# A change to a kernel

A Trainium2 kernel in Tile for eight cores. Each change is traced through the code before it is run; then its result is given, and at the end why.

## The inputs

From the reference program:

~~~python
kernel_name = 'mk_adj_resnorm_d2_adj_r2_95c6bc'
_drawn_inputs = setup_float32
def setup_float32(seed: int=0):
    np.random.seed(seed)
    _w = jnp.asarray
    def _rec_inputs():
        import jax
        import jax.numpy as jnp
        _gk = jax.random.key(0)
        x = -0.0002928 + 1 * jax.random.normal(jax.random.fold_in(_gk, 1), (2048, 512), jnp.float32)
        _a = jax.random.bernoulli(jax.random.fold_in(_gk, 2), 0.00390625, (2048, 2048))
        _a = jnp.logical_or(_a, jnp.swapaxes(_a, -1, -2))
        _a = jnp.logical_or(_a, jnp.eye(2048, dtype=bool))
        _af = _a.astype(jnp.float32)
        adj = _af
        return (x, adj)
    x, adj = _rec_inputs()
    def _L0_gnn_setup():
        import jax, jax.numpy as jnp
        import numpy as np
        N = 2048
        D_IN = 512
        H = 16
        DH = D_IN // H
        ALPHA = 0.2
        MASK_VAL = -65500.0
        key = jax.random.key(0)
        ks = jax.random.split(key, 7)
        x = jax.random.normal(ks[0], (N, D_IN), dtype=jnp.float32)
        adj = jax.random.randint(ks[1], (N, N), 0, 2).astype(jnp.float32)
        s = 1.0 / np.sqrt(D_IN)
        W_seq = jax.random.normal(ks[2], (D_IN, D_IN), dtype=jnp.float32) * s
        a1 = jax.random.normal(ks[3], (DH,), dtype=jnp.float32) / np.sqrt(DH)
        a2 = jax.random.normal(ks[4], (DH,), dtype=jnp.float32) / np.sqrt(DH)
        W_out = jax.random.normal(ks[5], (D_IN, D_IN), dtype=jnp.float32) * s
        b_out = jax.random.normal(ks[6], (D_IN,), dtype=jnp.float32) * 0.01
        return {'x': x, 'adj': adj, 'W_seq': W_seq, 'a1': a1, 'a2': a2, 'W_out': W_out, 'b_out': b_out}
    _L0_gnn_all = _L0_gnn_setup()
    _L0_gnn_in = {k: v for k, v in _L0_gnn_all.items() if k in ('W_seq', 'a1', 'a2', 'W_out', 'b_out')}
    del _L0_gnn_all
    def _L1_gnn_setup():
        import jax, jax.numpy as jnp
        import numpy as np
        N = 4096
        D = 512
        def adjacent_mat(adj):
            adj = adj + jnp.eye(adj.shape[0], dtype=adj.dtype)
            deg = jnp.sum(adj, axis=1)
            dinv = jnp.where(deg > 0, deg ** (-0.5), 0.0).astype(adj.dtype)
            return dinv[:, None] * adj * dinv[None, :]
        key = jax.random.key(0)
        k1, k2 = jax.random.split(key)
        x = jax.random.normal(k1, (N, D), dtype=jnp.float32)
        Coefficient2 = 1e-08 * jnp.ones((N, N), dtype=jnp.float32)
        A = jax.random.uniform(k2, (N, N), dtype=jnp.float32)
        return {'x': x, 'Coefficient2': Coefficient2, 'A': A}
    _L1_gnn_all = _L1_gnn_setup()
    _L1_gnn_in = {k: v for k, v in _L1_gnn_all.items() if k in ()}
    del _L1_gnn_all
    return {'x': x, 'adj': adj, 'L0_gnn_W_seq': _L0_gnn_in['W_seq'], 'L0_gnn_a1': _L0_gnn_in['a1'], 'L0_gnn_a2': _L0_gnn_in['a2'], 'L0_gnn_W_out': _L0_gnn_in['W_out'], 'L0_gnn_b_out': _L0_gnn_in['b_out']}
def setup_float32(seed=0):
    import zlib
    import numpy as np
    out = dict(_drawn_inputs(seed))
    spreads = {}
    factors = {}
    for name, (base, spread) in spreads.items():
        noise = np.random.default_rng([zlib.crc32(name.encode()), seed]).standard_normal(out[name].shape)
        drawn = base * np.exp(spread * noise) if base else spread * noise
        out[name] = jnp.asarray(drawn.astype(out[name].dtype))
    for name, factor in factors.items():
        out[name] = (out[name] * factor).astype(out[name].dtype)
    return out
def setup_inputs():
    return {k: jnp.asarray(v).astype(jnp.bfloat16) for k, v in setup_float32(0).items()}
~~~

## The kernel

This version passes the check below.

~~~python
from concourse import mybir
import concourse.bass as bass
from concourse.masks import make_identity
A = mybir.AluOpType
AF = mybir.ActivationFunctionType
BF = mybir.dt.bfloat16
F32 = mybir.dt.float32
AX = mybir.AxisListType
N, D, H, DH = 2048, 512, 16, 32
NI = 256
CLAMP = 40.0
LIMIT = 40.0
VW = H * (DH + 1)
VS = VW + 2
VR = VS + 2 * H
PATTERN = ("CBAA", "CBDB")
BIG = 2.0 ** 100
def input_shard_spec():
    return {"x": (("core_a", "core_b", "hbm"), None)}
def kernel(tc, ins, outs):
    nc = tc.nc
    x, adj, W, a1, a2, Wo, bo = (ins[k] for k in (
        "x", "adj", "L0_gnn_W_seq", "L0_gnn_a1", "L0_gnn_a2", "L0_gnn_W_out", "L0_gnn_b_out"))
    out = outs[0]
    with (
        tc.sbuf_pool(name="const", bufs=1) as cp,
        tc.sbuf_pool(name="big", bufs=1) as bp,
        tc.sbuf_pool(name="work", bufs=2) as wp,
        tc.sbuf_pool(name="relu", bufs=3) as rp,
        tc.sbuf_pool(name="R", bufs=6) as Rp,
        tc.sbuf_pool(name="exact", bufs=1) as xp,
        tc.psum_pool(name="pu", bufs=6) as pu,
        tc.psum_pool(name="pacc", bufs=1) as pacc,
    ):
        pm = pu
        Wt = bp.tile([128, 4, 512], BF, name="Wt")
        ab = cp.tile([128, 2, DH], BF, name="ab")
        nc.scalar.dma_start(out=ab[:, 0, :], in_=a1[:].partition_broadcast(128))
        nc.scalar.dma_start(out=ab[:, 1, :], in_=a2[:].partition_broadcast(128))
        nc.sync.dma_start(out=Wt[:], in_=W[:, :].rearrange("(t p) f -> p t f", p=128))
        xI = bp.tile([128, 2, 512], BF, name="xI")
        nc.sync.dma_start(out=xI[:], in_=x[:, :].rearrange("(t p) f -> p t f", p=128))
        pid = nc.sync.partition_id()
        arow = bp.tile([128, 2, N], BF, name="arow")
        for t in range(2):
            nc.sync.dma_start(out=arow[:, t, :], in_=adj[bass.ds(pid * NI + t * 128, 128), :])
        U16 = mybir.dt.uint16
        GT = bp.tile([128, 8, NI], BF, name="GT")
        V = bp.tile([128, 2, 8, VR], U16, name="V")
        Z = bp.tile([128, 2, 8, 512], BF, name="Z")
        Y = bp.tile([128, 2, 8, 512], BF, name="Y")
        O = bp.tile([128, 2, 8, 512], BF, name="O")
        ET = mybir.EngineType
        ENGS = {ET.PE, ET.DVE, ET.Activation, ET.Pool}
        with tc.collective(replica_groups=[list(range(8))], shared_outs=[GT[:], V[:], Z[:], Y[:], O[:]], sems=9) as cc:
            sm = cc.sems
            adjT = bp.tile([128, 16, NI], BF, name="adjT")
            warms = []
            SumT = bp.tile([128, 16, NI], BF, name="SumT")
            acl = bp.tile([128, 16, NI], BF, name="acl")
            def warm(n, out=None, rhs=None):
                if out is None:
                    warms.append(pm.tile([128, 512], F32, tag="m", name=f"warm{len(warms)}"))
                    out = warms[-1][:]
                if rhs is None:
                    rhs = zeros[:, 0:out.shape[1]]
                for _ in range(n):
                    nc.tensor.matmul(out, lhsT=zeros[:, 0:128], rhs=rhs, start=True, stop=True)
            def adj_block(t, tt, eng):
                pt = pm.tile([128, 8, 128], BF, tag="m", name=f"at{t}{tt}")
                for c in range(8):
                    nc.tensor.transpose(pt[:, c, :], arow[:, t, (2 * c + tt) * 128:(2 * c + tt + 1) * 128], ident[:])
                dst = adjT[:].rearrange("p (c two) i -> p two c i", two=2)[:, tt, :, t * 128:(t + 1) * 128]
                return eng(dst, pt[:])
            def sums(j4):
                d = nc.vector.tensor_tensor(out=SumT[:, 4 * j4:4 * j4 + 4, :], in0=acl[:, 4 * j4:4 * j4 + 4, :], in1=adjT[:, 4 * j4:4 * j4 + 4, :], op=A.add)
                tc.add_manual_dep(d.ins, last_mask.ins.name, mybir.DependencyInfo(mybir.DependencyClass.Sync, mybir.DependencyReason.DATA), reason="after the attention")
            sched = tc.manual_schedule(engines=ENGS)
            sched.__enter__()
            Wa = cp.tile([128, 4, 2, 128], BF, name="Wa")
            zeros = cp.tile([128, 512], BF, name="zeros")
            nc.vector.memset(zeros[:], 0.0)
            warm(7)
            nc.vector.memset(Wa[:], 0.0)
            ident = cp.tile([128, 128], BF, name="ident")
            make_identity(nc, ident[:])
            ones_bf = cp.tile([128, 128], BF, name="ones_bf")
            nc.vector.memset(ones_bf[:], 1.0)
            mhalf = cp.tile([128, 2], F32, name="mhalf")
            nc.vector.memset(mhalf[:], -0.5)
            degs = cp.tile([128, 2, 2], F32, name="degs")
            nc.vector.memset(degs[:], 1.0)
            Wl = cp.tile([128, 4, 2, H], BF, name="Wl")
            ohs = cp.tile([128, DH], F32, name="ohs")
            nc.vector.tensor_reduce(out=ohs[:], in_=ident[:].rearrange("p (r c) -> p c r", r=4), axis=AX.X, op=A.add)
            neg4 = cp.tile([128, 1], F32, name="neg4")
            nc.vector.tensor_scalar(out=neg4[:], in0=ohs[:, 4:5], scalar1=-1.0, scalar2=None, op0=A.mult)
            nc.vector.memset(neg4[32:64, :], 0.0)
            ohq = cp.tile([128, 4], F32, name="ohq")
            nc.vector.tensor_reduce(out=ohq[:], in_=ident[:].rearrange("p (q c) -> p q c", q=4), axis=AX.X, op=A.add)
            acol = cp.tile([128, 2], F32, name="acol")
            apr = cp.tile([128, 2, DH], F32, name="apr")
            nc.vector.tensor_tensor(out=apr[:], in0=ab[:], in1=ohs[:].unsqueeze(1).to_broadcast([128, 2, DH]), op=A.mult)
            nc.vector.tensor_reduce(out=acol[:], in_=apr[:], axis=AX.X, op=A.add)
            blk = cp.tile([128, 2, 4], BF, name="blk")
            for a in range(2):
                nc.vector.tensor_scalar(out=blk[:, a, :], in0=ohq[:], scalar1=acol[:, a:a + 1], scalar2=None, op0=A.mult)
            WT = bp.tile([128, 4, 512], BF, name="WT")
            for f in range(4):
                pt = pm.tile([128, 512], BF, tag="m", name=f"WTp{f}")
                for k in range(4):
                    nc.tensor.transpose(pt[:, k * 128:(k + 1) * 128], Wt[:, k, f * 128:(f + 1) * 128], ident[:])
                (nc.scalar.copy if f % 2 else nc.vector.tensor_copy)(WT[:, f, :], pt[:])
            xT = bp.tile([128, 4, NI], BF, name="xT")
            for kk in range(2):
                pt = pm.tile([128, 2, 256], BF, tag="m", name=f"xTp{kk}")
                for k in range(2):
                    for t in range(2):
                        nc.tensor.transpose(pt[:, k, t * 128:(t + 1) * 128], xI[:, t, (2 * kk + k) * 128:(2 * kk + k + 1) * 128], ident[:])
                (nc.scalar.copy if kk else nc.vector.tensor_copy)(xT[:, 2 * kk:2 * kk + 2, :], pt[:])
            wa = pm.tile([128, 4, 4, 2, 4], F32, tag="m", name="wa")
            for k in range(4):
                for f in range(4):
                    nc.tensor.matmul(wa[:, k, f].rearrange("p a q -> p (a q)"), lhsT=WT[:, f, k * 128:(k + 1) * 128],
                                     rhs=blk[:].rearrange("p a q -> p (a q)"), start=True, stop=True)
            Wh = Wa[:].rearrange("p k a (r c) -> p k a r c", c=32)[:, :, :, :, 0:4]
            nc.vector.tensor_copy(Wh[:, :, 1], wa[:, :, :, 1, :])
            nc.scalar.copy(Wh[:, :, 0], wa[:, :, :, 0, :])
            for a in (1, 0):
                nc.vector.tensor_tensor(out=Wl[:, :, a, :].rearrange("p k (r q) -> p k r q", q=4), in0=wa[:, :, :, a, :], in1=Wh[:, :, a], op=A.subtract)
            Vown = bp.tile([128, 2, VR], U16, name="Vown")
            nc.gpsimd.memset(Vown[:, :, VW:VS].bitcast(BF), 1.0)
            s1 = cp.tile([128, 2, H], F32, name="s1")
            s2c = cp.tile([128, 2, H], F32, name="s2c")
            Fih = cp.tile([128, 2, H], F32, name="Fih")
            GTown = bp.tile([128, NI], BF, name="GTown")
            CT = bp.tile([128, NI], BF, name="CT")
            def padded(a, dst):
                pt = pm.tile([128, NI], F32, tag="m", name=f"pad{a}")
                for k in range(4):
                    nc.tensor.matmul(pt[:], lhsT=Wa[:, k, a, :], rhs=xT[:, k, :], start=(k == 0), stop=(k == 3))
                nc.scalar.activation(dst, pt[:], AF.Exp, scale=0.8)
            def scores(a):
                scp = pm.tile([128, 2, H], F32, tag="m", name=f"scp{a}")
                for t in range(2):
                    o = scp[:, t, :]
                    for k in range(4):
                        lhsT = xT[:, k, t * 128:(t + 1) * 128]
                        nc.tensor.matmul(o.rearrange("p (r q) -> p r q", q=4), lhsT=lhsT,
                                         rhs=Wa[:, k, a, :].rearrange("p (r c) -> p r c", c=32)[:, :, 0:4], start=(k == 0), stop=False)
                        nc.tensor.matmul(o, lhsT=lhsT, rhs=Wl[:, k, a, :], start=False, stop=(k == 3))
                return scp
            def seq(t):
                ps = pm.tile([128, 512], F32, tag="m", name=f"seq{t}")
                for k in range(4):
                    nc.tensor.matmul(ps[:], lhsT=xT[:, k, t * 128:(t + 1) * 128], rhs=Wt[:, k, :], start=(k == 0), stop=(k == 3))
                Vh = Vown[:, t, 0:VW].bitcast(BF).rearrange("p (h d) -> p h d", h=H)
                nc.scalar.copy(Vh[:, :, DH], Fih[:, t, :])
                nc.vector.tensor_tensor(out=Vh[:, :, 0:DH], in0=ps[:].rearrange("p (h d) -> p h d", h=H),
                                        in1=Fih[:, t, :].unsqueeze(2).to_broadcast([128, H, DH]), op=A.mult)
                cc.remote_dma_broadcast_einops(V[:, t], Vown[:, t], remote_sem=sm[1 + t], repeat="R p f -> S p R f")
            off_edge = bp.tile([128, 2, 2, 4, 128], BF, name="off_edge")
            for t in range(2):
                for tt in range(2):
                    nc.gpsimd.tensor_scalar(out=off_edge[:, t, tt], in0=arow[:, t, :].rearrange("p (c two tt i) -> p c two tt i", two=2, tt=2, i=128)[:, :, 1, tt, :],
                                            scalar1=BIG, scalar2=-BIG, op0=A.mult, op1=A.add)
            padded(1, GTown[:])
            cc.remote_dma_broadcast_einops(GT[:], GTown[:], remote_sem=sm[0], repeat="R p f -> S p R f")
            s2p = scores(1)
            nc.vector.tensor_scalar(out=s2c[:], in0=s2p[:], scalar1=CLAMP, scalar2=-CLAMP, op0=A.min, op1=A.max)
            nc.scalar.activation(Fih[:], s2c[:], AF.Exp, scale=0.2)
            nc.vector.tensor_copy(Vown[:, :, VS:].bitcast(F32), s2p[:])
            padded(0, CT[:])
            seq(0)
            rhsA = bp.tile([128, 4, NI], BF, name="rhsA")
            for q in range(4):
                nc.vector.tensor_scalar(out=rhsA[:, q, :], in0=CT[:], scalar1=ohs[:, q:q + 1], scalar2=neg4[:], op0=A.mult, op1=A.add)
            adj_block(0, 0, nc.scalar.copy)
            seq(1)
            adj_block(0, 1, nc.vector.tensor_copy)
            s1p = scores(0)
            nc.scalar.copy(s1[:], s1p[:])
            cc.wait_inc(sm[0], 16, acquire=[GT[:]])
            for t in range(2):
                cc.wait_inc(sm[1 + t], 16, acquire=[V[:, t]])
            Wot = bp.tile([128, 4, 512], BF, name="Wot")
            brow = cp.tile([1, 512], BF, name="brow")
            x1 = bp.tile([128, 2, 512], F32, name="x1")
            zown = bp.tile([128, 2, 512], BF, name="zown")
            dz = bp.tile([128, 2, 512], F32, name="dz")
            yown = bp.tile([128, 2, 512], BF, name="yown")
            oown = bp.tile([128, 2, 512], BF, name="oown")
            def layernorm(dst, src):
                st = wp.tile([128, 6], F32, tag="st")
                nc.vector.bn_stats(out=st[:], in_=src)
                mv = wp.tile([128, 2], F32, tag="mv")
                nc.vector.bn_aggr(out=mv[:], in_=st[:])
                rs = wp.tile([128, 1], F32, tag="rs")
                nc.vector.tensor_scalar(out=rs[:], in0=mv[:, 1:2], scalar1=1e-5, scalar2=None, op0=A.add)
                nc.gpsimd.tensor_tensor(out=rs[:], in0=rs[:], in1=mhalf[:, 0:1], op=A.pow)
                nc.vector.tensor_scalar(out=dst, in0=src, scalar1=mv[:, 0:1], scalar2=rs[:], op0=A.subtract, op1=A.mult)
            steps = [(t, j) for t in range(2) for j in range(16)]
            accs, Rs, rls, banks = {}, {}, {}, {}
            hns = {}
            def vh(tt, c, h):
                return V[:, tt, c, 0:VW].bitcast(BF)[:, h * 33:h * 33 + 33]
            def rank(s):
                t, j = steps[s]
                tt, c = divmod(j, 8)
                kinds = PATTERN[s % len(PATTERN)]
                banks[s] = [pu.tile([128, 512], F32, tag="m", name=f"u{s}_{r}") for r in range(4)]
                for r in range(4):
                    nc.tensor.matmul(banks[s][r][:].rearrange("p (q i) -> p q i", q=4),
                                     lhsT=GT[32 * r:32 * r + 32, c, tt * 128:(tt + 1) * 128],
                                     rhs=rhsA[32 * r:32 * r + 32, :, t * 128:(t + 1) * 128], start=True, stop=(kinds[r] != "D"))
                for r in range(4):
                    if kinds[r] == "D":
                        nc.tensor.matmul(banks[s][r][:].rearrange("p (q i) -> p q i", q=4), lhsT=off_edge[:, t, tt, c // 2, :],
                                         rhs=ident[:].unsqueeze(1).to_broadcast([128, 4, 128]), start=False, stop=True)
            def mask_of(s):
                t, j = steps[s]
                tt, c = divmod(j, 8)
                return adjT[:, 2 * c + tt, t * 128:(t + 1) * 128]
            def mask4(s, n=4):
                return mask_of(s).unsqueeze(1).to_broadcast([128, n, 128])
            def slot(s, r):
                tiles = Rs[s]
                return tiles[r][:] if r < 2 else tiles[2][:, 4 * (r - 2):4 * (r - 2) + 4, :]
            def weights(s):
                kinds = PATTERN[s % len(PATTERN)]
                Rs[s] = [Rp.tile([128, 4, 128], BF, tag="R0", name=f"R{s}_0"), Rp.tile([128, 4, 128], BF, tag="R1", name=f"R{s}_1"),
                         Rp.tile([128, 8, 128], BF, tag="R2", name=f"R{s}_2")]
                r0 = rp.tile([128, 4, 128], BF, tag="r0", name=f"rl{s}_0")
                r2 = rp.tile([128, 8, 128], BF, tag="r2", name=f"rl{s}_2")
                rls[s] = [r0[:], None, r2[:, 0:4, :], r2[:, 4:8, :], r2]
                for r in range(4):
                    uv = banks[s][r][:].rearrange("p (q i) -> p q i", q=4)
                    if kinds[r] == "B":
                        nc.vector.scalar_tensor_tensor(out=slot(s, r), in0=uv, scalar=1.0 if r == 1 else 0.0, in1=mask4(s), op0=A.max, op1=A.mult)
                    else:
                        nc.scalar.activation(slot(s, r) if kinds[r] == "D" else rls[s][r], uv, AF.Relu)
                        if kinds[r] == "C":
                            nc.gpsimd.tensor_tensor(out=slot(s, r), in0=rls[s][r], in1=mask4(s), op=A.mult)
            def masks(s):
                kinds = PATTERN[s % len(PATTERN)]
                if kinds[2:] == "AA":
                    return nc.vector.tensor_tensor(out=Rs[s][2][:], in0=rls[s][4][:], in1=mask4(s, 8), op=A.mult)
                for r in range(4):
                    if kinds[r] == "A":
                        nc.vector.tensor_tensor(out=slot(s, r), in0=rls[s][r], in1=mask4(s), op=A.mult)
            def new_acc(t):
                if t not in accs:
                    accs[t] = pacc.tile([128, 2, 512], F32, tag="acc", name=f"acc{t}")
                return accs[t]
            def attend(s):
                t, j = steps[s]
                tt, c = divmod(j, 8)
                acc = new_acc(t)
                for k, w in ((0, 132), (1, 265)):
                    nc.tensor.matmul(acc[:, k, 0:w], lhsT=mask_of(s), rhs=V[:, tt, c, k * 264:k * 264 + w].bitcast(BF),
                                     start=(j == 0), stop=False)
                if t == 0 and 4 <= j:
                    for i in range(4 * (j - 4), 4 * (j - 4) + 4):
                        src, half = ((adjT, 1), (acl, 0), (acl, 1))[i // 16]
                        nc.tensor.matmul(acc[:, 0, 264 + half:265 + half], lhsT=src[:, i % 16, half * 128:(half + 1) * 128], rhs=ones_bf[:, 0:1],
                                         start=False, stop=False)
                for h in (4, 5, 6, 7, 8, 9, 10, 11, 12, 13, 14, 15, 0, 1, 2, 3):
                    k, hh = divmod(h, 8)
                    nc.tensor.matmul(acc[:, k, hh * 33:hh * 33 + 33], lhsT=slot(s, h // 4)[:, h % 4, :],
                                     rhs=vh(tt, c, h),
                                     start=False, stop=(j == 15 and h in (15, 3)))
            dinv = cp.tile([128, 2], F32, name="dinv")
            hdinv = cp.tile([128, 2], F32, name="hdinv")
            deg = cp.tile([128, 2], F32, name="deg")
            gpos = cp.tile([128, 2], F32, name="gpos")
            def degrees():
                nc.scalar.activation(deg[:], accs[0][:, 0, 264:266], AF.Copy, bias=1.0, scale=0.5)
                nc.scalar.activation(deg[:, 0:1], accs[0][:, 1, 264:265], AF.Identity, bias=deg[:, 0:1], scale=0.5)
            def degrees2():
                nc.vector.tensor_scalar(out=gpos[:], in0=deg[:], scalar1=0.0, scalar2=None, op0=A.is_gt)
                nc.vector.tensor_scalar(out=deg[:], in0=deg[:], scalar1=1e-30, scalar2=None, op0=A.max)
                nc.gpsimd.tensor_tensor(out=dinv[:], in0=deg[:], in1=mhalf[:], op=A.pow)
            def degrees3():
                nc.vector.tensor_scalar(out=degs[:, :, 0], in0=gpos[:], scalar1=-1e30, scalar2=1e30, op0=A.mult, op1=A.add)
                nc.vector.tensor_tensor(out=degs[:, :, 0], in0=degs[:, :, 0], in1=deg[:], op=A.max)
                nc.vector.tensor_tensor(out=dinv[:], in0=dinv[:], in1=gpos[:], op=A.mult)
                nc.vector.tensor_scalar(out=hdinv[:], in0=dinv[:], scalar1=0.5, scalar2=None, op0=A.mult)
            okc = cp.tile([1, 1], mybir.dt.int32, name="okc")
            big = cp.tile([128, 2], F32, name="big")
            ok = cp.tile([128, 2], BF, name="ok")
            okps = {}
            def guard(k):
                if k == 0:
                    nc.vector.tensor_reduce(out=big[:, 0:1], in_=V[:, :, :, VS:].bitcast(F32), axis=AX.XYZ, op=A.max, apply_absolute_value=True)
                    nc.vector.tensor_reduce(out=big[:, 1:2], in_=s1[:], axis=AX.XY, op=A.max, apply_absolute_value=True)
                elif k == 1:
                    nc.vector.tensor_scalar(out=ok[:], in0=big[:], scalar1=LIMIT, scalar2=None, op0=A.is_le)
                elif k == 2:
                    okps[0] = ps = pm.tile([1, 1], F32, tag="m", name="okps")
                    for i in range(2):
                        nc.tensor.matmul(ps[:], lhsT=ok[:, i:i + 1], rhs=ones_bf[:, 0:1], start=(i == 0), stop=(i == 1))
                    nc.scalar.copy(okc[:], ps[:])
                else:
                    return nc.values_load(okc[0:1, 0:1], min_val=0, max_val=256)
            hids, hTs, es, pss, accs_sb, mvs, rss = {}, {}, {}, {}, {}, {}, {}
            def evac(t):
                accs_sb[t] = a_sb = wp.tile([128, H, DH + 1], F32, tag="accsb", name=f"accsb{t}")
                for b in range(2):
                    nc.scalar.copy(a_sb[:, 8 * b:8 * b + 8, :], accs[t][:, b, 0:264].rearrange("p (h d) -> p h d", h=8))
            def exact(t):
                acc = accs[1]
                id32 = xp.tile([128, 128], F32, name=f"id32{t}", tag="id32")
                nc.vector.tensor_copy(id32[:], ident[:])
                off = xp.tile([128, N], BF, name=f"off{t}", tag="off")
                nc.vector.tensor_scalar(out=off[:], in0=arow[:, t, :], scalar1=-1.0, scalar2=None, op0=A.add)
                for b in range(2):
                    z264 = zeros[:, 0:264]
                    if t == 0:
                        nc.tensor.matmul(acc[:, b, 0:264], lhsT=zeros[:, 0:128], rhs=z264, start=False, stop=True)
                    nc.tensor.matmul(acc[:, b, 0:264], lhsT=zeros[:, 0:128], rhs=z264, start=True, stop=False)
                for h in range(H):
                    u = xp.tile([128, N], F32, name=f"xu{t}{h}", tag="xu")
                    def s2_row(q, n):
                        ps = pm.tile([128, 512], F32, tag="m", name=f"xs{t}{h}{q}{n}")
                        for k in range(4):
                            c, tt = divmod(4 * q + k, 2)
                            nc.tensor.matmul(ps[:, k * 128:(k + 1) * 128],
                                             lhsT=V[:, tt, c, VS + 2 * h:VS + 2 * h + 2].bitcast(F32).to_broadcast([128, 128]), rhs=id32[:],
                                             start=True, stop=True)
                        return ps
                    for q in range(4):
                        nc.vector.tensor_scalar(out=u[:, q * 512:(q + 1) * 512], in0=s2_row(q, 0)[:], scalar1=s1[:, t, h:h + 1], scalar2=None, op0=A.add)
                    nc.vector.scalar_tensor_tensor(out=u[:], in0=u[:], scalar=0.2, in1=u[:], op0=A.mult, op1=A.max)
                    nc.vector.scalar_tensor_tensor(out=u[:], in0=off[:], scalar=65500.0, in1=u[:], op0=A.mult, op1=A.add)
                    mx = wp.tile([128, 1], F32, tag="xm", name=f"xm{t}{h}")
                    nc.vector.tensor_reduce(out=mx[:], in_=u[:], axis=AX.X, op=A.max)
                    nc.vector.tensor_scalar(out=u[:], in0=u[:], scalar1=mx[:], scalar2=None, op0=A.subtract)
                    for q in range(4):
                        f = xp.tile([128, 512], F32, name=f"xf{t}{h}{q}", tag="xf")
                        nc.vector.tensor_scalar(out=f[:], in0=s2_row(q, 1)[:], scalar1=CLAMP, scalar2=-CLAMP, op0=A.min, op1=A.max)
                        uq = u[:, q * 512:(q + 1) * 512]
                        nc.vector.scalar_tensor_tensor(out=uq, in0=f[:], scalar=-0.2, in1=uq, op0=A.mult, op1=A.add)
                    w = [rp.tile([128, 8, 128], BF, tag="r2", name=f"xw{t}{h}{b}") for b in range(2)]
                    for b in range(2):
                        nc.scalar.activation(w[b][:].rearrange("p k i -> p (k i)"), u[:, b * 1024:(b + 1) * 1024], AF.Exp)
                    for q in range(4):
                        pt = pm.tile([128, 4, 128], BF, tag="m", name=f"xt{t}{h}{q}")
                        for k in range(4):
                            nc.tensor.transpose(pt[:, k, :], w[q // 2][:, 4 * (q % 2) + k, :], ident[:])
                        wT = rp.tile([128, 4, 128], BF, tag="r0", name=f"xwT{t}{h}{q}")
                        nc.vector.tensor_copy(wT[:], pt[:])
                        for k in range(4):
                            c, tt = divmod(4 * q + k, 2)
                            nc.tensor.matmul(acc[:, h // 8, (h % 8) * 33:(h % 8) * 33 + 33], lhsT=wT[:, k, :],
                                             rhs=vh(tt, c, h), start=False, stop=(t == 0 and h % 8 == 7 and q == 3 and k == 3))
            def norm(t, psum=False):
                rec = wp.tile([128, H], F32, tag="rec")
                hids[t] = hid = wp.tile([128, H, DH], BF, tag="hid", name=f"hid{t}")
                if not psum:
                    nc.vector.reciprocal(rec[:], accs_sb[t][:, :, DH])
                    nc.vector.tensor_tensor(out=hid[:], in0=accs_sb[t][:, :, 0:DH], in1=rec[:].unsqueeze(2).to_broadcast([128, H, DH]), op=A.mult)
                    return
                for b in range(2):
                    av = accs[1][:, b, 0:264].rearrange("p (h d) -> p h d", h=8)
                    nc.vector.reciprocal(rec[:, 8 * b:8 * b + 8], av[:, :, DH])
                    nc.vector.tensor_tensor(out=hid[:, 8 * b:8 * b + 8, :], in0=av[:, :, 0:DH],
                                            in1=rec[:, 8 * b:8 * b + 8].unsqueeze(2).to_broadcast([128, 8, DH]), op=A.mult)
            def hidT(t):
                hTs[t] = hT = wp.tile([128, 4, 128], BF, tag="hT", name=f"hT{t}")
                hv = hids[t][:].rearrange("p h d -> p (h d)")
                for b in range(2):
                    pt = pm.tile([128, 2, 128], BF, tag="m", name=f"ht{t}{b}")
                    for d in range(2):
                        nc.tensor.transpose(pt[:, d, :], hv[:, (2 * b + d) * 128:(2 * b + d + 1) * 128], ident[:])
                    nc.scalar.copy(hT[:, 2 * b:2 * b + 2, :], pt[:])
            def wout(t, part):
                cols = slice(part * 256, part * 256 + 256)
                ps = pm.tile([128, 256], F32, tag="m", name=f"wo{t}{part}")
                nc.tensor.matmul(ps[:], lhsT=ones_bf[0:1, :], rhs=brow[:, cols], start=True, stop=False)
                for dt in range(4):
                    nc.tensor.matmul(ps[:], lhsT=hTs[t][:, dt, :], rhs=Wot[:, dt, cols], start=False, stop=(dt == 3))
                if part == 0:
                    if t not in es:
                        es[t] = wp.tile([128, 512], F32, tag="e", name=f"e{t}")
                    if t not in accs_sb:
                        accs_sb[t] = wp.tile([128, H, DH + 1], F32, tag="accsb", name=f"accsb{t}")
                    pss[t] = accs_sb[t][:].rearrange("p h d -> p (h d)")[:, 0:512]
                nc.scalar.activation(es[t][:, cols], ps[:], AF.Exp)
                nc.scalar.activation(pss[t][:, cols], ps[:], AF.Relu)
            def resid(t, part):
                e = es[t]
                if part == 0:
                    nc.vector.scalar_tensor_tensor(out=e[:], in0=e[:], scalar=1.0, in1=xI[:, t, :], op0=A.min, op1=A.add)
                elif part == 1:
                    nc.vector.tensor_tensor(out=e[:], in0=pss[t], in1=e[:], op=A.add)
                elif part == 2:
                    st = wp.tile([128, 6], F32, tag="st")
                    nc.vector.bn_stats(out=st[:], in_=e[:])
                    mv = mvs.setdefault(t, None) or wp.tile([128, 2], F32, tag="mv", name=f"mv{t}")
                    mvs[t] = mv
                    nc.vector.bn_aggr(out=mv[:], in_=st[:])
                else:
                    mv = mvs[t]
                    rs = rss.setdefault(t, None) or wp.tile([128, 2], F32, tag="rs2", name=f"rs2_{t}")
                    rss[t] = rs
                    nc.vector.tensor_scalar(out=rs[:], in0=mv[:, 1:2].to_broadcast([128, 2]), scalar1=1e-5, scalar2=None, op0=A.add)
                    nc.vector.tensor_tensor(out=rs[:], in0=rs[:], in1=degs[:, t, :], op=A.mult)
                    nc.gpsimd.tensor_tensor(out=rs[:], in0=rs[:], in1=mhalf[:], op=A.pow)
            def make_z(t):
                e, mv, rs = es[t], mvs[t], rss[t]
                nc.vector.tensor_scalar(out=zown[:, t, :], in0=e[:], scalar1=mv[:, 0:1], scalar2=rs[:, 0:1], op0=A.subtract, op1=A.mult)
            def send_z(t):
                cc.remote_dma_broadcast_einops(Z[:, t], zown[:, t, :], remote_sem=sm[3 + t], repeat="R p f -> S p R f")
            def keep_x1(t):
                e, mv, rs = es[t], mvs[t], rss[t]
                nc.vector.tensor_scalar(out=x1[:, t, :], in0=e[:], scalar1=mv[:, 0:1], scalar2=rs[:, 1:2], op0=A.subtract, op1=A.mult)
                nc.vector.tensor_scalar(out=dz[:, t, :], in0=zown[:, t, :], scalar1=dinv[:, t:t + 1], scalar2=None, op0=A.mult)
            LAG = 5
            for s in range(32):
                rank(s)
                if s >= LAG:
                    attend(s - LAG)
                weights(s)
                if s >= 2:
                    masks(s - 2)
                if s == 2:
                    late = adj_block(1, 0, nc.scalar.copy)
                    for d in (nc.sync.dma_start(out=acl[:], in_=adj[:, bass.ds(pid * NI, NI)].rearrange("(t p) f -> p t f", p=128)),
                              nc.sync.dma_start(out=Wot[:], in_=Wo[:, :].rearrange("(t p) f -> p t f", p=128)),
                              nc.sync.dma_start(out=brow[:], in_=bo[:].unsqueeze(0))):
                        tc.add_manual_dep(d.ins, late.ins.name, mybir.DependencyInfo(mybir.DependencyClass.Sync, mybir.DependencyReason.DATA), reason="late load")
                if s == 3:
                    adj_block(1, 1, nc.scalar.copy)
                if s < 3:
                    warm(4, new_acc(0)[:, 0, 264:512])
                if s == 15 + LAG:
                    degrees()
                if s == 17 + LAG:
                    degrees2()
                if s == 19 + LAG:
                    degrees3()
                if s in (8, 9, 10):
                    guard(s - 8)
                if s == 15 + LAG:
                    evac(0)
                if s == 16 + LAG:
                    norm(0)
                if s == 17 + LAG:
                        hidT(0)
                if s in (18 + LAG, 19 + LAG):
                    wout(0, s - 18 - LAG)
                if 20 + LAG <= s < 24 + LAG:
                    resid(0, s - 20 - LAG)
                if s == 25 + LAG:
                    make_z(0)
                if s == 31:
                    okv = guard(3)
            last_mask = masks(30)
            masks(31)
            sched.__exit__(None, None, None)
            with tc.If(okv < 256, preferred_fallthrough_block=False):
                exact(0)
                norm(0, True)
                hidT(0)
                for part in range(2):
                    wout(0, part)
                for part in range(4):
                    resid(0, part)
                make_z(0)
                exact(1)
                nc.vector.memset(V[:], 0)
                for s in range(32 - LAG, 32):
                    for tile in Rs[s]:
                        nc.gpsimd.memset(tile[:], 0.0)
            with tc.manual_schedule(engines=ENGS):
                send_z(0)
                for s in range(32 - LAG, 32):
                    attend(s)
                keep_x1(0)
                for j4 in range(2):
                    sums(j4)
                norm(1, True)
                for j4 in range(2, 4):
                    sums(j4)
                hidT(1)
                for part in range(2):
                    wout(1, part)
                for part in range(4):
                    resid(1, part)
                make_z(1)
                send_z(1)
                keep_x1(1)
                def propagate(pss, lhs, src, tt):
                    for t in range(2):
                        for r in range(8):
                            nc.tensor.matmul(pss[t][:], lhsT=lhs[:, 2 * r + tt, t * 128:(t + 1) * 128], rhs=src[:, tt, r, :],
                                             start=(tt == 0 and r == 0), stop=(tt == 1 and r == 7))
                ps = [pm.tile([128, 512], F32, tag="m", name=f"y1_{t}") for t in range(2)]
                for tt in range(2):
                    cc.wait_inc(sm[3 + tt], 16, acquire=[Z[:, tt]])
                    propagate(ps, SumT, Z, tt)
                for t in range(2):
                    nc.vector.scalar_tensor_tensor(out=yown[:, t, :], in0=ps[t][:], scalar=hdinv[:, t:t + 1], in1=dz[:, t, :], op0=A.mult, op1=A.add)
                    cc.remote_dma_broadcast_einops(Y[:, t], yown[:, t, :], remote_sem=sm[5 + t], repeat="R p f -> S p R f")
                ps = [pm.tile([128, 512], F32, tag="m", name=f"y2_{t}") for t in range(2)]
                for tt in range(2):
                    cc.wait_inc(sm[5 + tt], 16, acquire=[Y[:, tt]])
                    propagate(ps, adjT, Y, tt)
                for t in range(2):
                    e = wp.tile([128, 512], F32, tag="e", name=f"f{t}")
                    nc.vector.tensor_tensor(out=e[:], in0=ps[t][:], in1=x1[:, t, :], op=A.add)
                    layernorm(oown[:, t, :], e[:])
                    cc.remote_dma_broadcast_einops(O[:, t], oown[:, t, :], remote_sem=sm[7 + t], repeat="R p f -> S p R f")
            for t in range(2):
                cc.wait_inc(sm[7 + t], 16, acquire=[O[:, t]])
        ov = out[:, :].rearrange("(r t p) f -> t p r f", t=2, p=128)
        for t in range(2):
            nc.sync.dma_start(out=ov[t], in_=O[:, t])
~~~

## The check

Each version is built for the chip and then run in the instruction-level simulator with its race detector on. The run must end, and the outputs must be finite and agree with the reference within bounds. A version can fail by a data race, a semaphore race, a deadlock, NaN or inf, wrong values, a read of memory that it has not written, or a refusal by the build. The simulator fills memory that was never written with NaN and refuses most reads of bytes that still belong to an earlier tile. Tile gives a tile its slot at its first write; tiles of one tag take their slots in the order in which the code first writes them, while other ready work may be reordered; a deadlock over slots is found when the kernel is built.

## Change 1, to the kernel above

~~~diff
--- before.py
+++ after.py
@@ -9,6 +9,7 @@
 N, D, H, DH = 2048, 512, 16, 32
 NI = 256
 CLAMP = 40.0
+GMAX = 2.0 ** 46
 LIMIT = 40.0
 VW = H * (DH + 1)
 VS = VW + 2
@@ -52,7 +53,7 @@
         O = bp.tile([128, 2, 8, 512], BF, name="O")
         ET = mybir.EngineType
         ENGS = {ET.PE, ET.DVE, ET.Activation, ET.Pool}
-        with tc.collective(replica_groups=[list(range(8))], shared_outs=[GT[:], V[:], Z[:], Y[:], O[:]], sems=9) as cc:
+        with tc.collective(replica_groups=[list(range(8))], shared_outs=[GT[:], V[:], Z[:], Y[:], O[:]], sems=15) as cc:
             sm = cc.sems
             adjT = bp.tile([128, 16, NI], BF, name="adjT")
             warms = []
@@ -140,6 +141,7 @@
                 for k in range(4):
                     nc.tensor.matmul(pt[:], lhsT=Wa[:, k, a, :], rhs=xT[:, k, :], start=(k == 0), stop=(k == 3))
                 nc.scalar.activation(dst, pt[:], AF.Exp, scale=0.8)
+                nc.vector.tensor_scalar(out=dst, in0=dst, scalar1=GMAX, scalar2=1.0 / GMAX, op0=A.min, op1=A.max)
             def scores(a):
                 scp = pm.tile([128, 2, H], F32, tag="m", name=f"scp{a}")
                 for t in range(2):
@@ -171,6 +173,9 @@
             nc.scalar.activation(Fih[:], s2c[:], AF.Exp, scale=0.2)
             nc.vector.tensor_copy(Vown[:, :, VS:].bitcast(F32), s2p[:])
             padded(0, CT[:])
+            s1p = scores(0)
+            nc.scalar.copy(s1[:], s1p[:])
+            nc.vector.tensor_reduce(out=Vown[:, :, VW + 1].bitcast(BF), in_=s1p[:], axis=AX.X, op=A.max, apply_absolute_value=True)
             seq(0)
             rhsA = bp.tile([128, 4, NI], BF, name="rhsA")
             for q in range(4):
@@ -178,8 +183,6 @@
             adj_block(0, 0, nc.scalar.copy)
             seq(1)
             adj_block(0, 1, nc.vector.tensor_copy)
-            s1p = scores(0)
-            nc.scalar.copy(s1[:], s1p[:])
             cc.wait_inc(sm[0], 16, acquire=[GT[:]])
             for t in range(2):
                 cc.wait_inc(sm[1 + t], 16, acquire=[V[:, t]])
@@ -193,7 +196,7 @@
             def layernorm(dst, src):
                 st = wp.tile([128, 6], F32, tag="st")
                 nc.vector.bn_stats(out=st[:], in_=src)
-                mv = wp.tile([128, 2], F32, tag="mv")
+                mv = wp.tile([128, 2], F32, tag="mvb")
                 nc.vector.bn_aggr(out=mv[:], in_=st[:])
                 rs = wp.tile([128, 1], F32, tag="rs")
                 nc.vector.tensor_scalar(out=rs[:], in0=mv[:, 1:2], scalar1=1e-5, scalar2=None, op0=A.add)
@@ -292,7 +295,7 @@
             def guard(k):
                 if k == 0:
                     nc.vector.tensor_reduce(out=big[:, 0:1], in_=V[:, :, :, VS:].bitcast(F32), axis=AX.XYZ, op=A.max, apply_absolute_value=True)
-                    nc.vector.tensor_reduce(out=big[:, 1:2], in_=s1[:], axis=AX.XY, op=A.max, apply_absolute_value=True)
+                    nc.vector.tensor_reduce(out=big[:, 1:2], in_=V[:, :, :, VW + 1].bitcast(BF), axis=AX.XY, op=A.max, apply_absolute_value=True)
                 elif k == 1:
                     nc.vector.tensor_scalar(out=ok[:], in0=big[:], scalar1=LIMIT, scalar2=None, op0=A.is_le)
                 elif k == 2:
@@ -315,8 +318,6 @@
                 nc.vector.tensor_scalar(out=off[:], in0=arow[:, t, :], scalar1=-1.0, scalar2=None, op0=A.add)
                 for b in range(2):
                     z264 = zeros[:, 0:264]
-                    if t == 0:
-                        nc.tensor.matmul(acc[:, b, 0:264], lhsT=zeros[:, 0:128], rhs=z264, start=False, stop=True)
                     nc.tensor.matmul(acc[:, b, 0:264], lhsT=zeros[:, 0:128], rhs=z264, start=True, stop=False)
                 for h in range(H):
                     u = xp.tile([128, N], F32, name=f"xu{t}{h}", tag="xu")
@@ -352,7 +353,7 @@
                         for k in range(4):
                             c, tt = divmod(4 * q + k, 2)
                             nc.tensor.matmul(acc[:, h // 8, (h % 8) * 33:(h % 8) * 33 + 33], lhsT=wT[:, k, :],
-                                             rhs=vh(tt, c, h), start=False, stop=(t == 0 and h % 8 == 7 and q == 3 and k == 3))
+                                             rhs=vh(tt, c, h), start=False, stop=(h % 8 == 7 and q == 3 and k == 3))
             def norm(t, psum=False):
                 rec = wp.tile([128, H], F32, tag="rec")
                 hids[t] = hid = wp.tile([128, H, DH], BF, tag="hid", name=f"hid{t}")
@@ -409,8 +410,8 @@
             def make_z(t):
                 e, mv, rs = es[t], mvs[t], rss[t]
                 nc.vector.tensor_scalar(out=zown[:, t, :], in0=e[:], scalar1=mv[:, 0:1], scalar2=rs[:, 0:1], op0=A.subtract, op1=A.mult)
-            def send_z(t):
-                cc.remote_dma_broadcast_einops(Z[:, t], zown[:, t, :], remote_sem=sm[3 + t], repeat="R p f -> S p R f")
+            def send_z(t, n=0):
+                cc.remote_dma_broadcast_einops(Z[:, t], zown[:, t, :], remote_sem=sm[3 + t + n], repeat="R p f -> S p R f")
             def keep_x1(t):
                 e, mv, rs = es[t], mvs[t], rss[t]
                 nc.vector.tensor_scalar(out=x1[:, t, :], in0=e[:], scalar1=mv[:, 0:1], scalar2=rs[:, 1:2], op0=A.subtract, op1=A.mult)
@@ -453,66 +454,66 @@
                     resid(0, s - 20 - LAG)
                 if s == 25 + LAG:
                     make_z(0)
-                if s == 31:
-                    okv = guard(3)
             last_mask = masks(30)
             masks(31)
-            sched.__exit__(None, None, None)
-            with tc.If(okv < 256, preferred_fallthrough_block=False):
-                exact(0)
-                norm(0, True)
-                hidT(0)
-                for part in range(2):
-                    wout(0, part)
-                for part in range(4):
-                    resid(0, part)
-                make_z(0)
-                exact(1)
-                nc.vector.memset(V[:], 0)
-                for s in range(32 - LAG, 32):
-                    for tile in Rs[s]:
-                        nc.gpsimd.memset(tile[:], 0.0)
-            with tc.manual_schedule(engines=ENGS):
-                send_z(0)
-                for s in range(32 - LAG, 32):
-                    attend(s)
-                keep_x1(0)
-                for j4 in range(2):
-                    sums(j4)
-                norm(1, True)
-                for j4 in range(2, 4):
-                    sums(j4)
-                hidT(1)
-                for part in range(2):
-                    wout(1, part)
-                for part in range(4):
-                    resid(1, part)
-                make_z(1)
-                send_z(1)
-                keep_x1(1)
-                def propagate(pss, lhs, src, tt):
-                    for t in range(2):
-                        for r in range(8):
-                            nc.tensor.matmul(pss[t][:], lhsT=lhs[:, 2 * r + tt, t * 128:(t + 1) * 128], rhs=src[:, tt, r, :],
-                                             start=(tt == 0 and r == 0), stop=(tt == 1 and r == 7))
-                ps = [pm.tile([128, 512], F32, tag="m", name=f"y1_{t}") for t in range(2)]
+            for s in range(32 - LAG, 32):
+                attend(s)
+            send_z(0)
+            keep_x1(0)
+            norm(1, True)
+            for j4 in range(4):
+                sums(j4)
+            hidT(1)
+            for part in range(2):
+                wout(1, part)
+            for part in range(4):
+                resid(1, part)
+            make_z(1)
+            send_z(1)
+            keep_x1(1)
+            def propagate(pss, lhs, src, tt):
+                for t in range(2):
+                    for r in range(8):
+                        nc.tensor.matmul(pss[t][:], lhsT=lhs[:, 2 * r + tt, t * 128:(t + 1) * 128], rhs=src[:, tt, r, :],
+                                         start=(tt == 0 and r == 0), stop=(tt == 1 and r == 7))
+            def second_layer(sems, n):
+                ps = [pm.tile([128, 512], F32, tag="m", name=f"y1_{n}{t}") for t in range(2)]
                 for tt in range(2):
-                    cc.wait_inc(sm[3 + tt], 16, acquire=[Z[:, tt]])
+                    cc.wait_inc(sems[tt], 16, acquire=[Z[:, tt]])
                     propagate(ps, SumT, Z, tt)
                 for t in range(2):
                     nc.vector.scalar_tensor_tensor(out=yown[:, t, :], in0=ps[t][:], scalar=hdinv[:, t:t + 1], in1=dz[:, t, :], op0=A.mult, op1=A.add)
-                    cc.remote_dma_broadcast_einops(Y[:, t], yown[:, t, :], remote_sem=sm[5 + t], repeat="R p f -> S p R f")
-                ps = [pm.tile([128, 512], F32, tag="m", name=f"y2_{t}") for t in range(2)]
+                    cc.remote_dma_broadcast_einops(Y[:, t], yown[:, t, :], remote_sem=sems[2 + t], repeat="R p f -> S p R f")
+                ps = [pm.tile([128, 512], F32, tag="m", name=f"y2_{n}{t}") for t in range(2)]
                 for tt in range(2):
-                    cc.wait_inc(sm[5 + tt], 16, acquire=[Y[:, tt]])
+                    cc.wait_inc(sems[2 + tt], 16, acquire=[Y[:, tt]])
                     propagate(ps, adjT, Y, tt)
                 for t in range(2):
-                    e = wp.tile([128, 512], F32, tag="e", name=f"f{t}")
+                    e = es[t]
                     nc.vector.tensor_tensor(out=e[:], in0=ps[t][:], in1=x1[:, t, :], op=A.add)
                     layernorm(oown[:, t, :], e[:])
-                    cc.remote_dma_broadcast_einops(O[:, t], oown[:, t, :], remote_sem=sm[7 + t], repeat="R p f -> S p R f")
+                    cc.remote_dma_broadcast_einops(O[:, t], oown[:, t, :], remote_sem=sems[4 + t], repeat="R p f -> S p R f")
+            second_layer(sm[3:9], 0)
+            okv = guard(3)
+            sched.__exit__(None, None, None)
             for t in range(2):
                 cc.wait_inc(sm[7 + t], 16, acquire=[O[:, t]])
+            with tc.If(okv < 256, preferred_fallthrough_block=False):
+                accs[1] = pacc.tile([128, 2, 512], F32, tag="acc", name="accx")
+                for t in range(2):
+                    exact(t)
+                    norm(t, True)
+                    hidT(t)
+                    for part in range(2):
+                        wout(t, part)
+                    for part in range(4):
+                        resid(t, part)
+                    make_z(t)
+                    send_z(t, 6)
+                    keep_x1(t)
+                second_layer(sm[9:15], 1)
+                for t in range(2):
+                    cc.wait_inc(sm[13 + t], 16, acquire=[O[:, t]])
         ov = out[:, :].rearrange("(r t p) f -> t p r f", t=2, p=128)
         for t in range(2):
             nc.sync.dma_start(out=ov[t], in_=O[:, t])
~~~

### Trace

1. Hunks in order.
 - `GMAX` is a new constant.
 - `sems=15` replaces 9.
 - `padded` gains a VectorE clamp in place on `dst` (GTown, CT).
 - `scores(0)` and the `s1` copy move ahead of `seq(0)`, with a new `tensor_reduce` into `Vown[:, :, VW + 1]`.
 - `layernorm` takes tag `mvb`.
 - `guard(0)` reads column VW+1 of V instead of `s1`.
 - `exact` loses its closing matmul, and its `stop` no longer depends on t.
 - `send_z` takes an offset.
 - The main schedule now runs through `second_layer(sm[3:9], 0)`.
 - `guard(3)` moves to the end, the O waits come before the If, and the If holds a whole second run on sm[9:15] with a new `accx` tile.

2. Semaphores by index. `send_z(t)` uses sm[3], sm[4]. In `second_layer(sm[3:9], 0)`, `sems[tt]` is sm[3], sm[4], `sems[2 + t]` is sm[5], sm[6] and `sems[4 + t]` is sm[7], sm[8]. The later waits take `sm[7 + t]`. In the branch, `send_z(t, 6)` gives sm[9], sm[10], Y gives sm[11], sm[12], and O gives sm[13], sm[14], matching `sm[13 + t]`. The highest index, 14, lies inside 15. Each semaphore has one round of increments and one wait for 16, so no wait can be met by another round.

3. Is the spare column really spare? VW = 16·33 = 528, VS = 530, VR = 562. The `attend` matmul with k=1 reads V from 264 to 264+265 = 529, exclusive, so column 528 (the ones) is the last one read. Column 529 was memset to 1.0 and no matmul reads it. `vh` ends at 15·33+33 = 528. The degree count stays intact.

4. Who writes 529 before it is sent? The Pool memset of `Vown[:, :, VW:VS]` comes first; the reduce on VectorE follows, with a tracked overlap. `seq(0)` issues the broadcast of `Vown[:, 0]` later, and the reduce already covers both t. On arrival, `cc.wait_inc(sm[1 + t], 16, acquire=[V[:, t]])` precedes `guard(0)` at s=8. Every byte that guard reads has been written and acquired.

5. Operand legality of the reduce. Input [128,2,16] F32 in PSUM, output [128,2] BF at byte 1058 with step 1124, both multiples of 2 as SBUF alignment demands. It is a maximum, so nothing is summed in bf16; the Trainium skill does not say what the builder checks here. The bitcast is between two 2-byte types. `guard(0)` reduces [128,2,8] over XY into [128,1], which fits.

6. `scores(0)` earlier: are its inputs ready? It reads xT, `Wa[:, k, 0, :]` and `Wl[:, k, 0, :]`; the loop `for a in (1, 0)` filled both Wl halves long before. The bank scp0 is read by ScalarE (`s1`) and VectorE (the reduce). The PSUM page says even two reads in one bank and quadrant collide; Tile orders same-bank accesses of two engines. PSUM tag `m` is first written pad1, scp1, pad0, scp0, seq0, at00, and each tile's consumer follows in code order, so no slot cycle forms.

7. Clamp. `dst` is bf16 in SBUF; ACT writes it, VectorE rewrites it on exactly the same elements, and then the GT broadcast or `rhsA` reads it. Does it alter values? 2^46 is near exp(0.8·40) = 2^46.17. With x of unit scale and weights over √512 and √32, scores are a few units, so the clamp does nothing; padded rows hold exp(0)=1.

8. Schedule tail. `attend(27..31)` needs R slots: 6 buffers per tag, the last five plus none new. acc1 starts at s=21 after `degrees()` and `evac(0)` at s=20 have read acc0, as before. At j=15 heads 15 and 3 stop both banks, so the removed closing matmul no longer has an open group to end, and `norm(1, True)` reads closed groups. VectorE then runs `sums(0..3)`; `last_mask` is set before, and masks(30) has pattern CBAA, so it returns an instruction. The acl, Wot and brow loads hang on `late` from s=2, long past.

9. Work tags. `e` holds es[0] and es[1] in two slots; `second_layer` writes `es[t]` after `keep_x1(t)` has read it, on the same engine with tracked order. `mv` holds mv0 and mv1, still needed in the branch, so `layernorm` would have wanted a third slot; `mvb` gives it its own. `rs2` holds two, `accsb` two. `hid` and `hT` in the branch take a third tile whose slot was last read before it.

10. Space, with 32-byte padding.
 - const: 6176.
 - big: 144160 (V 17984, Z/Y/O 49152, adjT/SumT/acl 24576, Vown 2272, rest 50176).
 - work: 12928 with mvb's 64.
 - relu: 9216.
 - R: 24576.
 - exact: 14848.
 The total is 211904 against the about 208 KiB that the SBUF page leaves. It fits by about 900, the growth being 64. PSUM stays at 6 + 2 banks, because `accx` reuses tag `acc` after `norm(1, True)`.

11. Can the cores diverge at the If? `big` now comes from V alone, which all eight cores hold alike, so `okv` agrees everywhere. With these inputs all 128·2 flags are 1, the sum is 256, and `okv < 256` is false. The branch is built and skipped.

12. Had it run, could a Z rewrite hit a peer still reading? The two O waits precede the If. A peer sends O[:, 1] only after y2, hence after its Z and Y reads. Both O halves from all cores are counted, which orders it.

13. Inside the branch, names: `accs[1]` is reassigned before `exact(t)`, and its first write is `start=True` on columns 0:264 of both banks, which are all that `norm` reads. V and Rs are no longer cleared, and nothing after the branch needs them cleared. es, pss, mvs and rss are found in their dicts. Whether the collective helper accepts sends and waits inside an If is not shown in the printed lines.

14. `okv = guard(3)` reads okc written at s=10, long before; it is used directly by the If after the schedule closes. The output DMA reads O, acquired before the If.

15. Weighing. No fault was followed to a failure. The riskiest new access is the write and remote read of column VW+1, closed by the reduce standing ahead of `seq(0)` and by the V acquire before `guard(0)`. What remains is builder behaviour over remote sends under an If and the bf16 reduce. The forecast is a pass.

Verdict before the run: it passes the check (chance of passing: 74 in 100).

### Result

The version passed the check.

## Why change 1 passed

A near version deadlocked:

~~~text
concourse.bass_interp.DeadlockException: Deadlock detected!
Tile f00_1823 (needed by I-1824, InstTensorTensor from kernel.py::493) is waiting for a slot of tag 'e' of pool 'work' (bufs=2); all of that tag's slots are held by e0_1280, e1_1721.
If the tiles on a line above must be live at the same time, raise bufs= for their tag or give some of them another tag.
Core 0, ins I-1826, InstBNStats from kernel.py::198 deadlocked waiting for instruction I-1824, InstTensorTensor from kernel.py::493 to complete in instruction I-1826
Core 0, ins I-1828, InstBNStatsAggregate from kernel.py::200 deadlocked waiting for instruction I-1826, InstBNStats from kernel.py::198 to complete in instruction I-1828
[cut]
~~~

From that version to this one:

~~~diff
--- before.py
+++ after.py
@@ -197,5 +197,5 @@
                 st = wp.tile([128, 6], F32, tag="st")
                 nc.vector.bn_stats(out=st[:], in_=src)
-                mv = wp.tile([128, 2], F32, tag="mv")
+                mv = wp.tile([128, 2], F32, tag="mvb")
                 nc.vector.bn_aggr(out=mv[:], in_=st[:])
                 rs = wp.tile([128, 1], F32, tag="rs")
@@ -490,5 +490,5 @@
                     propagate(ps, adjT, Y, tt)
                 for t in range(2):
-                    e = wp.tile([128, 512], F32, tag="e", name=f"f{n}{t}")
+                    e = es[t]
                     nc.vector.tensor_tensor(out=e[:], in0=ps[t][:], in1=x1[:, t, :], op=A.add)
                     layernorm(oown[:, t, :], e[:])
~~~

The most fragile place is the two-slot `work` tags. In the `tc.If` arm, after the first `second_layer`, `wout(t, part)` accesses `es[t]` again, and `resid(t, part)`, `make_z(t)` and `keep_x1(t)` access `es[t]` and `mvs[t]` again. Those tiles therefore stay live across that call, and both slots of `e` are taken by `e0` and `e1`.

The message shows the near version's third tile, `f00_1823`, needed by `InstTensorTensor` I-1824, waiting while "all of that tag's slots are held by e0_1280, e1_1721". The rule comes from the message: with bufs=2, a third tile waits until one of the two is released, and here no release can come before the arm. The passing line `e = es[t]` asks for no new tile. It overwrites `es[t]` after `keep_x1(t)` read it, and the arm's `wout` rewrites it before reading.

`layernorm`'s `mv` has the same shape: `mvs[0]` and `mvs[1]` fill its two slots, and tag `mvb` gives it its own. The message does not name `mv`; that a third `mv` tile would block too follows from the code and was not run alone.

In the passing kernel before the change, the arm stood ahead of the second layer, so nothing touched `es` after `keep_x1(1)` and `f{t}` could take a freed slot.

On a chip. No chip run of this version is shown, and a pass in the simulator leaves that open.

The trace in hindsight. Step 9 decided it: `e` and `mv` each hold two tiles, `es[t]` is reused and `mvb` spares a third `mv` slot. It did not say that a third `e` would deadlock, and step 15 ranked column VW+1 as the riskiest place.

Step 12 gives a false reason for a true conclusion: the two O waits are not what orders the Z rewrite. `cc.wait_inc` executes nothing by itself and delays this core's later accesses of O, whereas `send_z(t, 6)` uses `zown` and Z. The order comes through Y. The arm's `zown` is made from `es[t]`, which the arm's `wout` may rewrite only after the first `second_layer` has written the y2 sums into it and `layernorm` has read them. Those sums wait for both Y halves from all eight cores, and each core makes its two Y halves from the sums that its Z reads feed. With these inputs the arm is very likely skipped, so this was not run.

The pass settles that the build accepts the bf16 max reduce and remote sends inside the If, left open in steps 5 and 13. The sum in step 10 recomputes to 211904.

To carry over. When a conditional arm that reuses tiles is moved behind later code, count for each pool tag the tiles that the arm still accesses, and check that the code in between needs at one time no more slots of that tag than `bufs=` leaves free. Do not count a `cc.wait_inc` that executes nothing by itself and stands before the arm as ordering sends that never touch its `acquire=` buffers, unless something that they wait for, or that stands ahead of them on their queue, waits for its count, as an access to those buffers after it does.
